# DLRM tower: embedding lookups, pairwise dot products and three dense layers

A Trainium2 kernel in raw Bass, and a series of changes to it. Each change is traced through the code, then its result is given.

The kernel takes the batch in chunks of 512 samples, four chunks for its 2048 output rows, and each chunk in four tiles of 128. Nineteen tables are gathered row by row with indirect DMAs from GpSimd, and seven are looked up by one-hot matmuls on the tensor engine. The tensor engine transposes the rows, forms each sample's feature products in `gram_bank`, turns them back through `cols_bank` and `pairs_bank`, and runs three dense layers, the first two with operands split into `hi` and `lo` parts. The scalar and vector engines evacuate PSUM: in `copy_products` the vector engine serves the even units from `gram_bank[0]` and the scalar engine the odd units from `gram_bank[1]`. Each engine runs its own stream, ordered against the others by semaphores, whose wait values inside the chunk loop grow with the chunk index `c`, and several PSUM banks and SBUF buffers are reused within a chunk.

## The inputs

The reference program's inputs, by name, type and shape:

~~~text
r_dense_features: float32 [2048, 128]
ids: int32 [2048, 26]
tbl_0: float32 [12500, 128]
tbl_1: float32 [1250, 128]
tbl_2: float32 [12500, 128]
tbl_3: float32 [125000, 128]
tbl_4: float32 [12500, 128]
tbl_5: float32 [12500, 128]
tbl_6: float32 [1000, 128]
tbl_7: float32 [1250, 128]
tbl_8: float32 [1250, 128]
tbl_9: float32 [1000, 128]
tbl_10: float32 [1250, 128]
tbl_11: float32 [12500, 128]
tbl_12: float32 [1250, 128]
tbl_13: float32 [12500, 128]
tbl_14: float32 [12500, 128]
tbl_15: float32 [1000, 128]
tbl_16: float32 [1000, 128]
tbl_17: float32 [1000, 128]
tbl_18: float32 [1000, 128]
tbl_19: float32 [12500, 128]
tbl_20: float32 [1000, 128]
tbl_21: float32 [1250, 128]
tbl_22: float32 [1000, 128]
tbl_23: float32 [1250, 128]
tbl_24: float32 [1250, 128]
tbl_25: float32 [1000, 128]
W_top1: float32 [607, 512]
b_top1: float32 [512]
W_top2: float32 [512, 256]
b_top2: float32 [256]
W_top3: float32 [256, 1]
~~~

## The kernel

This version passes the check below.

~~~python
from contextlib import ExitStack
import concourse.bass as bass
from concourse import mybir
F32 = mybir.dt.float32
F32R = mybir.dt.float32r
I32 = mybir.dt.int32
ALU = mybir.AluOpType
ACT = mybir.ActivationFunctionType
P = 128
LOOKED_UP = (6, 9, 15, 16, 17, 18, 20)
GATHERED = tuple(f for f in range(26) if f not in LOOKED_UP)
FEATURES = 1 + len(GATHERED) + len(LOOKED_UP)
ROWS = 1 + len(GATHERED)
LOOKUPS = len(LOOKED_UP)
PAIRS = FEATURES * (FEATURES - 1) // 2
LATER = FEATURES - 1
BANK = 512
TILES = 4
CHUNK = TILES * P
GROUP = 4
GROUPS = P // GROUP
TALL = GROUP * FEATURES
WIDE = GROUP * LATER
QUAD = 32
ACROSS = (GROUP - 1) * QUAD + QUAD - 4
TURN = BANK // P
TURNS = -(-ROWS // TURN)
UNIT_BANKS = 2
PER_BANK = BANK // WIDE
UNIT = UNIT_BANKS * PER_BANK
UNITS = GROUPS // UNIT
COLS_TURNS = -(-LATER // TURN)
K_PAIRS = 3
PK = PAIRS // K_PAIRS
K1 = 1 + K_PAIRS
K_ROWS = 8
HOTS = LOOKUPS * K_ROWS
H1_SLOTS = 2
HOT_SLOTS = 4
ID_SLOTS = 2
BLOCKS = {
    ("unit", 2, 0): 4, ("unit", 2, 1): 4, ("unit", 2, 2): 4, ("unit", 2, 3): 4,
    ("unit", 3, 0): 4, ("unit", 3, 1): 4, ("unit", 3, 2): 4, ("unit", 3, 3): 4,
    ("columns", 6): 4, ("pairs", 2): 4,
    ("layer1", 0): 4, ("layer1", 1): 4, ("layer1", 2): 4, ("layer1", 3): 4,
}
FIRST_HOTS = ("unit", 1, 2)
LATE = 4
assert sum(BLOCKS.values()) == HOTS and sum(n for step, n in BLOCKS.items() if step[0] == "unit") == LATE * K_ROWS
STEPS = ([("unit", t, u) for t in range(TILES) for u in range(UNITS)] + [("columns", g) for g in range(COLS_TURNS)]
         + [("pairs", k) for k in range(K_PAIRS)] + [("layer1", n) for n in range(4)])
LAYER2_AFTER = ((), (0,), (), (1, 2))
DMA = 16
def offset(row):
    return row * FEATURES - row * (row + 1) // 2
def turn_range(g):
    return g * TURN, min((g + 1) * TURN, ROWS)
def turns_before(u, awaited):
    if awaited and u >= UNITS - 1:
        return range(TURNS - 1, TURNS - 1 + (u == UNITS))
    return range(-(-u * TURNS // UNITS), min(-(-(u + 1) * TURNS // UNITS), TURNS))
def blocks_before(step):
    return sum(BLOCKS.get(before, 0) for before in STEPS[:STEPS.index(step)])
def blocks_after(*step):
    return range(blocks_before(step), blocks_before(step) + BLOCKS.get(step, 0))
def hots_after(*step):
    ahead = [min(n + HOT_SLOTS, HOTS) for n in (blocks_before(step), blocks_before(step) + BLOCKS.get(step, 0))]
    if STEPS.index(step) <= STEPS.index(FIRST_HOTS):
        return range(ahead[1] if step == FIRST_HOTS else 0)
    return range(ahead[0], ahead[1])
def dlrm_tower(nc, dense, ids, ids_t, tables, w1, b1, w2, b2, w3, out):
    B, D = dense.shape
    H1, H2 = w1.shape[1], w2.shape[1]
    N1, N2 = H1 // P, H2 // P
    chunks = B // CHUNK
    RK = tables[LOOKED_UP[0]].shape[0] // K_ROWS
    assert D == P and PK * K_PAIRS == PAIRS and B % CHUNK == 0
    assert all(tables[f].shape[0] == RK * K_ROWS for f in LOOKED_UP) and K_ROWS % HOT_SLOTS == 0
    first_pair, dense_again = D, D + PAIRS
    ALL_TURNS, ALL_UNITS = TILES * TURNS, TILES * UNITS
    COLS_STEPS = (-(-COLS_TURNS // 2), COLS_TURNS // 2)
    with ExitStack() as ctx:
        def sb(name, shape, dt=F32):
            return ctx.enter_context(nc.sbuf_tensor(name, shape, dt))
        def sem(name):
            return ctx.enter_context(nc.semaphore(name))
        ident = sb("ident", [P, P])
        w1_hi = sb("w1_hi", [P, K1, H1], F32R)
        w1_lo = sb("w1_lo", [P, K1, H1], F32R)
        w2_hi = sb("w2_hi", [P, N1, H2], F32R)
        w2_lo = sb("w2_lo", [P, N1, H2], F32R)
        w3_sb = sb("w3_sb", [P, N2])
        b1_sb = sb("b1_sb", [P, N1])
        b2_sb = sb("b2_sb", [P, N2])
        table_hi = sb("table_hi", [RK, LOOKUPS, K_ROWS, D], F32R)
        table_lo = sb("table_lo", [RK, LOOKUPS, K_ROWS, D], F32R)
        row_number = sb("row_number", [RK, K_ROWS])
        row_number_int = sb("row_number_int", [RK, K_ROWS], I32)
        index = sb("index", [P, TILES, 26], I32)
        rows = sb("rows", [P, TILES, ROWS, D])
        turned = sb("turned", [P, 2, GROUPS, TALL])
        table_ids = sb("table_ids", [RK, ID_SLOTS, CHUNK], I32)
        one_hot = sb("one_hot", [RK, HOT_SLOTS, CHUNK], F32R)
        looked_up = sb("looked_up", [P, LOOKUPS, CHUNK])
        input_hi = sb("input_hi", [P, K1, CHUNK], F32R)
        input_lo = sb("input_lo", [P, K1, CHUNK], F32R)
        gram = sb("gram", [P, TILES * GROUPS, LATER])
        h1_hi = sb("h1_hi", [P, H1_SLOTS, CHUNK], F32R)
        h1_lo = sb("h1_lo", [P, H1_SLOTS, CHUNK], F32R)
        h2 = sb("h2", [P, N2, CHUNK])
        pairs = turned[:, (TILES - 1) % 2].rearrange("p i f -> p (i f)")[:, 0:GROUP * PAIRS].rearrange("p (q f) -> p q f", q=GROUP)
        h1_whole = gram[:].rearrange("p a f -> p (a f)")[:, 0:N1 * CHUNK].rearrange("p (n b) -> p n b", n=N1)
        y = h2[0:1, 0, :]
        raw = [room[0:RK, n * K_ROWS * D:(n + 1) * K_ROWS * D]
               for room in (turned[:].rearrange("p a i f -> p (a i f)"), h2[:].rearrange("p n b -> p (n b)"))
               for n in range(room.shape[1] // (K_ROWS * D))][0:LOOKUPS]
        w1_raw = gram[:].rearrange("p a f -> p (a f)")[:, 0:(K1 + 1) * H1].rearrange("p (k n) -> p k n", k=K1 + 1)
        w2_raw = looked_up[:, LOOKUPS - 2:LOOKUPS].rearrange("p s b -> p (s b)")
        assert N1 * H2 == 2 * CHUNK
        turn_bank = [ctx.enter_context(nc.psum_tensor(f"turn_bank{i}", [P, TURN, P], F32)) for i in range(2)]
        gram_bank = [ctx.enter_context(nc.psum_tensor(f"gram_bank{i}", [P, UNIT_BANKS, BANK], F32)) for i in range(2)]
        late_bank = [ctx.enter_context(nc.psum_tensor(f"late_bank{i}", [P, BANK], F32)) for i in range(2)]
        ident_made = sem("ident_made")
        numbers_made = sem("numbers_made")
        numbers_ready = sem("numbers_ready")
        weights_loaded = sem("weights_loaded")
        table_loaded = [sem(f"table_loaded{s}") for s in range(LOOKUPS)]
        hi_made = sem("hi_made")
        lo_made = sem("lo_made")
        w1_merged = sem("w1_merged")
        w1_hi_made = sem("w1_hi_made")
        w1_lo_made = sem("w1_lo_made")
        w2_hi_made = sem("w2_hi_made")
        w2_lo_made = sem("w2_lo_made")
        index_loaded = [sem(f"index_loaded{t}") for t in range(TILES)]
        dense_loaded = [sem(f"dense_loaded{t}") for t in range(TILES)]
        ids_loaded = [sem(f"ids_loaded{s}") for s in range(LOOKUPS)]
        gathers_begun = sem("gathers_begun")
        gathered = [[sem(f"gathered{t}_{g}") for g in range(TURNS)] for t in range(TILES)]
        one_hot_made = sem("one_hot_made")
        one_hot_used = sem("one_hot_used")
        found_copied = sem("found_copied")
        found_placed = sem("found_placed")
        rows_turned = sem("rows_turned")
        rows_copied = sem("rows_copied")
        gram_done = sem("gram_done")
        gaps_cleared = sem("gaps_cleared")
        gram_copied = [sem(f"gram_copied{i}") for i in range(2)]
        cols_turned = sem("cols_turned")
        cols_copied = [sem(f"cols_copied{i}") for i in range(2)]
        pairs_turned = sem("pairs_turned")
        pairs_hi_made = sem("pairs_hi_made")
        pairs_split = sem("pairs_split")
        dense_hi_made = sem("dense_hi_made")
        dense_split = sem("dense_split")
        h1_summed = sem("h1_summed")
        h1_made = sem("h1_made")
        h1_hi_made = sem("h1_hi_made")
        h1_split = sem("h1_split")
        h1_used = sem("h1_used")
        h2_summed = sem("h2_summed")
        h2_made = sem("h2_made")
        y_summed = sem("y_summed")
        y_copied = sem("y_copied")
        stored = sem("stored")
        w1_rows = w1[first_pair:first_pair + PAIRS, :].rearrange("(k p) n -> p k n", p=PK)
        weight_loads = [
            (w1_raw[:, 0, :], w1[0:D, :]),
            (w1_raw[0:PK, 1:K1, :], w1_rows),
            (w1_raw[:, K1, :], w1[dense_again:dense_again + D, :]),
            (w2_raw.rearrange("p (k n) -> p k n", k=N1), w2.rearrange("(k p) n -> p k n", p=P)),
            (w3_sb[:], w3),
            (b1_sb[:], b1),
            (b2_sb[:], b2),
        ]
        index_tiles = ids.rearrange("(n p) f -> n p f", p=P)
        dense_tiles = dense.rearrange("(n p) d -> n p d", p=P)
        free_bank = [gram_bank[i][:, b, :] for b in range(UNIT_BANKS) for i in range(2)]
        whole_turn_bank = [turn_bank[i][:].rearrange("p f b -> p (f b)") for i in range(2)]
        cols_bank = [*whole_turn_bank, *free_bank, whole_turn_bank[0]]
        pairs_bank = free_bank[0:K_PAIRS]
        h1_bank = [late_bank[n % 2][:] for n in range(N1)]
        h2_bank = [free_bank[K_PAIRS], free_bank[0]]
        y_bank = late_bank[0][0:1, :]
        assert len(cols_bank) == COLS_TURNS and len(h2_bank) == N2 and len(LAYER2_AFTER) == N1
        def copy_products(engine, c, n):
            mine = int(engine is nc.scalar)
            copy = nc.scalar.copy if mine else nc.vector.tensor_copy
            engine.wait_ge(gram_done, c * ALL_UNITS + n + 1)
            of = gram_bank[mine][0:ACROSS, 0, 0:UNIT * LATER].rearrange("p (k f) -> p k f", k=UNIT)
            copy(gram[0:ACROSS, n * UNIT:(n + 1) * UNIT, :], of).then_inc(gram_copied[mine], 1)
        def copy_cols(engine, c, g):
            copy = nc.scalar.copy if g % 2 else nc.vector.tensor_copy
            if g < 2:
                engine.wait_ge(dense_split, (c + 2) * TILES)
            engine.wait_ge(cols_turned, c * COLS_TURNS + g + 1)
            for i in range(g * TURN, min((g + 1) * TURN, LATER)):
                of = cols_bank[g][:, i % TURN * P:(i % TURN + 1) * P].rearrange("p (q f) -> p q f", q=GROUP)
                last = copy(pairs[:, :, offset(i):offset(i + 1)], of[:, :, i + 1:FEATURES])
            last.then_inc(cols_copied[g % 2], 1)
        def found_bank(s):
            return late_bank[s % 2][:] if s < LATE else whole_turn_bank[(s + 1) % 2]
        def height(k):
            return P if k == 0 else PK
        block = ctx.enter_context(nc.Block())
        @block.sync
        def _(sp):
            def load_tile(c, t):
                sp.wait_ge(rows_copied, c * ALL_TURNS + (t + 1) * TURNS)
                of = bass.ds(c * TILES + t, 1)
                sp.dma_start(index[:, t, :], index_tiles[of].rearrange("n p f -> p (n f)")).then_inc(index_loaded[t], DMA)
                sp.dma_start(rows[:, t, 0, :], dense_tiles[of].rearrange("n p d -> p (n d)")).then_inc(dense_loaded[t], DMA)
            def load_ids(c, s):
                if s >= ID_SLOTS:
                    sp.wait_ge(one_hot_made, c * HOTS + (s - ID_SLOTS + 1) * K_ROWS)
                sp.dma_start(table_ids[:, s % ID_SLOTS, :],
                             ids_t[LOOKED_UP[s], bass.ds(c * CHUNK, CHUNK)].partition_broadcast(RK)).then_inc(ids_loaded[s], DMA)
            def store(c):
                sp.wait_ge(y_copied, c + 2)
                sp.dma_start(out[bass.ds(c * CHUNK, CHUNK), :].rearrange("b n -> n b"), y).then_inc(stored, DMA)
            load_tile(0, 0)
            for s in range(LOOKUPS):
                sp.dma_start(raw[s], tables[LOOKED_UP[s]].rearrange("(p k) d -> p (k d)", k=K_ROWS)).then_inc(table_loaded[s], DMA)
                if s < ID_SLOTS:
                    load_ids(0, s)
                if s == 2:
                    load_tile(0, 1)
            load_ids(0, ID_SLOTS)
            for to, of in weight_loads:
                sp.dma_start(to, of).then_inc(weights_loaded, DMA)
            for s in range(ID_SLOTS + 1, LOOKUPS):
                load_ids(0, s)
            for t in range(2, TILES):
                load_tile(0, t)
            with sp.Fori(1, chunks) as c:
                load_tile(c, 0)
                sp.wait_ge(one_hot_made, c * HOTS)
                for s in range(ID_SLOTS):
                    load_ids(c, s)
                load_tile(c, 1)
                load_tile(c, 2)
                load_ids(c, ID_SLOTS)
                load_tile(c, 3)
                for s in range(ID_SLOTS + 1, LOOKUPS):
                    load_ids(c, s)
                store(c - 1)
            store(chunks - 1)
            sp.wait_ge(stored, (chunks + 1) * DMA)
        @block.gpsimd
        def _(pool):
            pool.memset(ident[:], 0.0).then_inc(ident_made, 1)
            pool.iota(row_number_int[:], pattern=[[1, K_ROWS]], base=0, channel_multiplier=K_ROWS).then_inc(numbers_made, 1)
            pool.wait_ge(ident_made, 1)
            pool.affine_select(out=ident[:], in_=ident[:], compare_op=ALU.not_equal, fill=1.0, base=0,
                               pattern=[[-1, P]], channel_multiplier=1).then_inc(ident_made, 1)
            with pool.Fori(0, chunks) as c:
                for t in range(TILES):
                    pool.wait_ge(index_loaded[t], (c + 1) * DMA)
                    pool.sem_inc(gathers_begun, 1)
                    for n, f in enumerate(GATHERED):
                        pool.indirect_dma_start(
                            out=rows[:, t, n + 1, :], out_offset=None, in_=tables[f],
                            in_offset=bass.IndirectOffsetOnAxis(ap=index[:, t, f:f + 1], axis=0),
                        ).then_inc(gathered[t][(n + 1) // TURN], DMA)
        @block.tensor
        def _(pe):
            def look_up(c, blocks):
                for n in blocks:
                    s, k = divmod(n, K_ROWS)
                    if k == 0 and s >= LATE:
                        pe.wait_ge(rows_copied, (c + 1) * ALL_TURNS)
                    if k == 0 and s >= 2:
                        pe.wait_ge(found_copied, (c + 1) * LOOKUPS + s - 1)
                    pe.wait_ge(one_hot_made, c * HOTS + n + 1)
                    hot = one_hot[:, n % HOT_SLOTS, :]
                    bank = found_bank(s)
                    pe.matmul(bank, table_hi[:, s, k, :], hot, start=k == 0, stop=False)
                    pe.matmul(bank, table_lo[:, s, k, :], hot, start=False, stop=k == K_ROWS - 1).then_inc(one_hot_used, 1)
            def turn_rows(c, t, turns):
                for g in turns:
                    n = t * TURNS + g
                    f0, f1 = turn_range(g)
                    if g == 0:
                        pe.wait_ge(dense_loaded[t], (c + 1) * DMA)
                        pe.wait_ge(found_copied, (c + 2) * LOOKUPS)
                    pe.wait_ge(gathered[t][g], (c + 1) * DMA * (f1 - f0 - (g == 0)))
                    pe.wait_ge(rows_copied, (c + 1) * ALL_TURNS + n - 1)
                    for f in range(f0, f1):
                        last = pe.transpose(turn_bank[n % 2][:, f - f0, :], rows[:, t, f, :], ident[:])
                    last.then_inc(rows_turned, 1)
            def products(c, t, u):
                if u == 0:
                    pe.wait_ge(rows_copied, (c + 1) * ALL_TURNS + (t + 1) * TURNS)
                    pe.wait_ge(found_placed, (c + 1) * TILES + t + 1)
                n = t * UNITS + u
                pe.wait_ge(gram_copied[n % 2], (c + 1) * (ALL_UNITS // 2) + n // 2)
                for k in range(UNIT):
                    for q in range(GROUP):
                        sample = turned[:, t % 2, u * UNIT + k, q * FEATURES:(q + 1) * FEATURES]
                        last = pe.matmul(gram_bank[n % 2][q * QUAD:q * QUAD + FEATURES, 0, k * LATER:(k + 1) * LATER],
                                         sample, sample[:, 0:LATER], start=True, stop=True)
                last.then_inc(gram_done, 1)
            def turn_products(c, g):
                if g == 0:
                    for i in range(2):
                        pe.wait_ge(gram_copied[i], (c + 2) * (ALL_UNITS // 2))
                if g == COLS_TURNS - 1:
                    pe.wait_ge(cols_copied[0], c * COLS_STEPS[0] + 1)
                for i in range(g * TURN, min((g + 1) * TURN, LATER)):
                    last = pe.transpose(cols_bank[g][:, i % TURN * P:i % TURN * P + ACROSS], gram[0:ACROSS, :, i],
                                        ident[0:ACROSS, 0:ACROSS])
                last.then_inc(cols_turned, 1)
            def turn_pairs(c, k):
                if k == 0:
                    for i in range(2):
                        pe.wait_ge(cols_copied[i], (c + 1) * COLS_STEPS[i])
                to = pairs_bank[k][0:PK, :].rearrange("p (t q i) -> p q t i", q=GROUP, i=GROUPS)
                for q in range(GROUP):
                    last = pe.transpose(to[:, q], pairs[:, q, k * PK:(k + 1) * PK], ident[:])
                last.then_inc(pairs_turned, 1)
            def add_layer1(c, n, k):
                p, cols = height(k), slice(n * P, (n + 1) * P)
                for w, x in ((w1_hi, input_hi), (w1_hi, input_lo), (w1_lo, input_hi)):
                    last = pe.matmul(h1_bank[n], w[0:p, k, cols], x[0:p, k, :],
                                     start=k == 0 and x is input_hi and w is w1_hi, stop=k == K1 - 1 and w is w1_lo)
                return last
            def dense_ahead(c, n, more):
                if n == 0:
                    pe.wait_ge(dense_split, (c + 2) * TILES)
                    pe.wait_ge(y_copied, c + 1)
                if more:
                    pe.wait_ge(found_copied, (c + 2) * LOOKUPS + LATE - 1 + n)
                add_layer1(c, n, 0)
            def layer1(c, n):
                if n >= 2:
                    pe.wait_ge(h1_made, (c + 1) * N1 + n - 1)
                for k in range(int(n < 2), K1):
                    if n == 0:
                        pe.wait_ge(pairs_split, c * K_PAIRS + k)
                    last = add_layer1(c, n, k)
                last.then_inc(h1_summed, 1)
            def layer2(c, k):
                pe.wait_ge(h1_split, c * N1 + k + 1)
                for n in range(N2):
                    for w, x in ((w2_hi, h1_hi), (w2_hi, h1_lo), (w2_lo, h1_hi)):
                        last = pe.matmul(h2_bank[n], w[:, k, n * P:(n + 1) * P], x[:, k % H1_SLOTS, :],
                                         start=k == 0 and x is h1_hi and w is w2_hi, stop=k == N1 - 1 and w is w2_lo)
                    if k == N1 - 1:
                        last.then_inc(h2_summed, 1)
                    elif n == N2 - 1:
                        last.then_inc(h1_used, 1)
            def layer3(c):
                for k in range(N2):
                    pe.wait_ge(h2_made, (c + 1) * N2 + k + 1)
                    last = pe.matmul(y_bank, w3_sb[:, k:k + 1], h2[:, k, :], start=k == 0, stop=k == N2 - 1)
                last.then_inc(y_summed, 1)
            def work_off(c, more):
                for t in range(TILES):
                    awaited = not more and t == TILES - 2
                    for u in range(UNITS):
                        if t + 1 < TILES:
                            turn_rows(c, t + 1, turns_before(u, awaited))
                        products(c, t, u)
                        if more:
                            if blocks_before(("unit", t, u)) == 0:
                                pe.wait_ge(y_copied, c + 1)
                            look_up(c + 1, blocks_after("unit", t, u))
                    if awaited:
                        turn_rows(c, t + 1, turns_before(UNITS, awaited))
                dense_ahead(c, 0, more)
                for g in range(COLS_TURNS):
                    turn_products(c, g)
                    if more:
                        if g == COLS_TURNS - 1:
                            pe.wait_ge(cols_copied[1], c * COLS_STEPS[1] + 1)
                        look_up(c + 1, blocks_after("columns", g))
                for k in range(K_PAIRS):
                    turn_pairs(c, k)
                    if more:
                        look_up(c + 1, blocks_after("pairs", k))
                dense_ahead(c, 1, more)
                for n in range(N1):
                    layer1(c, n)
                    if more:
                        look_up(c + 1, blocks_after("layer1", n))
                    for k in LAYER2_AFTER[n]:
                        layer2(c, k)
                if more:
                    turn_rows(c + 1, 0, range(0, 2))
                layer2(c, N1 - 1)
                if more:
                    turn_rows(c + 1, 0, range(2, TURNS))
                layer3(c)
            for s in range(LOOKUPS):
                pe.wait_ge(lo_made, s + 1)
                look_up(0, range(s * K_ROWS, (s + 1) * K_ROWS))
            pe.wait_ge(ident_made, 2)
            pe.wait_ge(gaps_cleared, 2)
            turn_rows(0, 0, range(TURNS))
            pe.wait_ge(weights_loaded, len(weight_loads) * DMA)
            pe.wait_ge(w1_lo_made, K1)
            pe.wait_ge(w2_lo_made, 1)
            with pe.Fori(0, chunks - 1) as c:
                work_off(c, True)
            work_off(chunks - 1, False)
        @block.scalar
        def _(act):
            def copy_found(c, blocks):
                for n in blocks:
                    s = n // K_ROWS
                    if n == 0:
                        act.wait_ge(found_placed, (c + 1) * TILES)
                    if n % K_ROWS == K_ROWS - 1:
                        act.wait_ge(one_hot_used, (c + 1) * HOTS + n + 1)
                        bank = found_bank(s)
                        nc.scalar.copy(looked_up[:, s, :], bank).then_inc(found_copied, 1)
            def copy_rows(c, t, turns):
                for g in turns:
                    n = t * TURNS + g
                    if g == 0:
                        act.wait_ge(dense_split, (c + 1) * TILES + t - 1)
                    act.wait_ge(rows_turned, c * ALL_TURNS + n + 1)
                    f0, f1 = turn_range(g)
                    to = turned[:, t % 2].rearrange("p i (q f) -> p f q i", q=GROUP)
                    of = turn_bank[n % 2][:, 0:f1 - f0, :].rearrange("p f (q i) -> p f q i", q=GROUP)
                    nc.scalar.copy(to[:, f0:f1], of).then_inc(rows_copied, 1)
            def copy_pairs(c, k):
                act.wait_ge(pairs_turned, c * K_PAIRS + k + 1)
                nc.scalar.copy(input_hi[0:PK, 1 + k, :], pairs_bank[k][0:PK, :]).then_inc(pairs_hi_made, 1)
            def relu1(c, n):
                act.wait_ge(h1_summed, c * N1 + n + 1)
                nc.scalar.activation(h1_whole[:, n, :], h1_bank[n], ACT.Relu,
                                     bias=b1_sb[:, n:n + 1]).then_inc(h1_made, 1)
            def relu2(c, n):
                if n == 0:
                    act.wait_ge(stored, (c + 1) * DMA)
                act.wait_ge(h2_summed, c * N2 + n + 1)
                nc.scalar.activation(h2[:, n, :], h2_bank[n], ACT.Relu,
                                     bias=b2_sb[:, n:n + 1]).then_inc(h2_made, 1)
            def copy_output(c):
                act.wait_ge(y_summed, c + 1)
                nc.scalar.copy(y, y_bank).then_inc(y_copied, 1)
            def work_off(c, more):
                for t in range(TILES):
                    awaited = not more and t == TILES - 2
                    for u in range(UNITS):
                        if t + 1 < TILES:
                            copy_rows(c, t + 1, turns_before(u, awaited))
                        if u % 2:
                            copy_products(act, c, t * UNITS + u)
                        if more:
                            copy_found(c + 1, blocks_after("unit", t, u))
                    if awaited:
                        copy_rows(c, t + 1, turns_before(UNITS, awaited))
                for g in range(COLS_TURNS):
                    if g % 2:
                        copy_cols(act, c, g)
                    if more:
                        copy_found(c + 1, blocks_after("columns", g))
                for k in range(K_PAIRS):
                    copy_pairs(c, k)
                    if more:
                        copy_found(c + 1, blocks_after("pairs", k))
                for n in range(N1):
                    relu1(c, n)
                    if more:
                        copy_found(c + 1, blocks_after("layer1", n))
                if more:
                    copy_rows(c + 1, 0, range(0, 2))
                for n in range(N2):
                    relu2(c, n)
                if more:
                    copy_rows(c + 1, 0, range(2, TURNS))
                copy_output(c)
            act.sem_inc(rows_copied, ALL_TURNS)
            act.sem_inc(found_copied, LOOKUPS)
            act.sem_inc(found_placed, TILES)
            act.sem_inc(gram_copied[1], ALL_UNITS // 2)
            act.sem_inc(h1_made, N1)
            act.sem_inc(h2_made, N2)
            act.sem_inc(y_copied, 1)
            act.sem_inc(stored, DMA)
            for s in range(LOOKUPS):
                act.wait_ge(table_loaded[s], DMA)
                nc.scalar.copy(table_hi[:, s].rearrange("p k d -> p (k d)"), raw[s]).then_inc(hi_made, 1)
            for s in range(LOOKUPS):
                if s == LOOKUPS - 2:
                    act.wait_ge(w2_lo_made, 1)
                copy_found(0, range(s * K_ROWS, (s + 1) * K_ROWS))
                if s == LOOKUPS - 3:
                    act.wait_ge(w1_merged, 1)
                    nc.scalar.copy(w2_hi[:].rearrange("p k n -> p (k n)"), w2_raw).then_inc(w2_hi_made, 1)
                    for k in range(K1):
                        nc.scalar.copy(w1_hi[0:height(k), k], w1_raw[0:height(k), k]).then_inc(w1_hi_made, 1)
            act.wait_ge(lo_made, LOOKUPS)
            act.wait_ge(w1_lo_made, K1)
            copy_rows(0, 0, range(TURNS))
            with act.Fori(0, chunks - 1) as c:
                work_off(c, True)
            work_off(chunks - 1, False)
        @block.vector
        def _(dve):
            def one_hots(c, blocks):
                for n in blocks:
                    s, k = divmod(n, K_ROWS)
                    if k == 0:
                        dve.wait_ge(ids_loaded[s], (c + 1) * DMA)
                    dve.wait_ge(one_hot_used, (c + 1) * HOTS + n - HOT_SLOTS + 1)
                    nc.vector.tensor_tensor(one_hot[:, n % HOT_SLOTS, :], table_ids[:, s % ID_SLOTS, :],
                                            row_number[:, k:k + 1].broadcast_to([RK, CHUNK]), ALU.is_equal).then_inc(one_hot_made, 1)
            def copy(to, of):
                return nc.vector.tensor_tensor(to, of, of, ALU.max)
            def place_found(c, t):
                dve.wait_ge(found_copied, (c + 2) * LOOKUPS)
                if t >= 2:
                    dve.wait_ge(gram_done, c * ALL_UNITS + (t - 1) * UNITS)
                to = turned[:, t % 2].rearrange("p i (q f) -> p f q i", q=GROUP)[:, ROWS:FEATURES]
                of = looked_up[:, :, t * P:(t + 1) * P].rearrange("p s (q i) -> p s q i", q=GROUP)
                copy(to, of).then_inc(found_placed, 1)
            def split_dense(c, t):
                samples = slice(t * P, (t + 1) * P)
                dense_t = turned[:, t % 2].rearrange("p i (q f) -> p f q i", q=GROUP)[:, 0]
                hi, lo = (part[:, 0, samples].rearrange("p (q i) -> p q i", q=GROUP) for part in (input_hi, input_lo))
                copy(hi, dense_t).then_inc(dense_hi_made, 1)
                dve.wait_ge(dense_hi_made, c * TILES + t + 1)
                nc.vector.tensor_tensor(lo, dense_t, hi.bitcast(F32), ALU.subtract).then_inc(dense_split, 1)
            def split_pairs(c, k):
                dve.wait_ge(pairs_hi_made, c * K_PAIRS + k + 1)
                nc.vector.tensor_tensor(input_lo[0:PK, 1 + k, :], pairs_bank[k][0:PK, :],
                                        input_hi[0:PK, 1 + k, :].bitcast(F32), ALU.subtract).then_inc(pairs_split, 1)
            def split_h1(c, n, more):
                if n >= H1_SLOTS:
                    dve.wait_ge(h1_used, c * (N1 - 1) + n - H1_SLOTS + 1)
                dve.wait_ge(h1_made, (c + 1) * N1 + n + 1)
                of_whole = copy if more else nc.vector.tensor_copy
                of_whole(h1_hi[:, n % H1_SLOTS, :], h1_whole[:, n, :]).then_inc(h1_hi_made, 1)
                dve.wait_ge(h1_hi_made, c * N1 + n + 1)
                nc.vector.tensor_tensor(h1_lo[:, n % H1_SLOTS, :], h1_whole[:, n, :],
                                        h1_hi[:, n % H1_SLOTS, :].bitcast(F32), ALU.subtract).then_inc(h1_split, 1)
            def work_off(c, more):
                place_found(c, 0)
                place_found(c, 1)
                for t in range(TILES):
                    for u in range(UNITS):
                        if u % 2 == 0:
                            copy_products(dve, c, t * UNITS + u)
                        if u == 0 and 0 < t < TILES - 1:
                            place_found(c, t + 1)
                        if u + 1 == UNITS:
                            split_dense(c, t)
                        if more:
                            one_hots(c + 1, hots_after("unit", t, u))
                for g in range(COLS_TURNS):
                    if g % 2 == 0:
                        copy_cols(dve, c, g)
                    if more:
                        one_hots(c + 1, hots_after("columns", g))
                for k in range(K_PAIRS):
                    split_pairs(c, k)
                    if more:
                        one_hots(c + 1, hots_after("pairs", k))
                for n in range(N1):
                    if more:
                        one_hots(c + 1, hots_after("layer1", n))
                    split_h1(c, n, more)
            dve.sem_inc(gram_copied[0], ALL_UNITS // 2)
            dve.sem_inc(one_hot_used, HOTS)
            dve.sem_inc(dense_split, TILES)
            for i in range(2):
                nc.vector.memset(gram_bank[i][:, 0, 0:UNIT * WIDE // GROUP], 0.0).then_inc(gaps_cleared, 1)
            dve.wait_ge(numbers_made, 1)
            nc.vector.tensor_copy(row_number[:], row_number_int[:]).then_inc(numbers_ready, 1)
            dve.wait_ge(numbers_ready, 1)
            one_hots(0, range(HOT_SLOTS))
            for s in range(LOOKUPS):
                dve.wait_ge(hi_made, s + 1)
                nc.vector.tensor_tensor(table_lo[:, s].rearrange("p k d -> p (k d)"), raw[s],
                                        table_hi[:, s].rearrange("p k d -> p (k d)").bitcast(F32), ALU.subtract).then_inc(lo_made, 1)
                one_hots(0, range(max(HOT_SLOTS, s * K_ROWS), (s + 1) * K_ROWS))
                if s == LOOKUPS - 3:
                    dve.wait_ge(weights_loaded, len(weight_loads) * DMA)
                    nc.vector.tensor_tensor(w1_raw[:, 0], w1_raw[:, 0], w1_raw[:, K1], ALU.add).then_inc(w1_merged, 1)
                if s == LOOKUPS - 1:
                    dve.wait_ge(w2_hi_made, 1)
                    nc.vector.tensor_tensor(w2_lo[:].rearrange("p k n -> p (k n)"), w2_raw,
                                            w2_hi[:].rearrange("p k n -> p (k n)").bitcast(F32), ALU.subtract).then_inc(w2_lo_made, 1)
                    for k in range(K1):
                        dve.wait_ge(w1_hi_made, k + 1)
                        nc.vector.tensor_tensor(w1_lo[0:height(k), k], w1_raw[0:height(k), k],
                                                w1_hi[0:height(k), k].bitcast(F32), ALU.subtract).then_inc(w1_lo_made, 1)
            dve.wait_ge(w1_lo_made, K1)
            dve.wait_ge(lo_made, LOOKUPS)
            with dve.Fori(0, chunks - 1) as c:
                work_off(c, True)
            work_off(chunks - 1, False)
_TABLES = [f"tbl_{i}" for i in range(26)]
_INS = ["r_dense_features", "ids", *_TABLES, "W_top1", "b_top1", "W_top2", "b_top2", "W_top3"]
_BY_PARTITION = ("b_top1", "b_top2", "W_top3")
def _rows_by_slot(d):
    at = {}
    for a in range(FEATURES):
        for b in range(a + 1, FEATURES):
            at[a, b] = d + len(at)
    table = [0] + [1 + f for f in GATHERED + LOOKED_UP]
    order = [at[tuple(sorted((table[a], table[b])))] for a in range(FEATURES) for b in range(a + 1, FEATURES)]
    return list(range(d)) + order + list(range(d + PAIRS, d + PAIRS + d))
def kernel(**inputs):
    import numpy as _np
    import concourse.bacc as _bacc
    from concourse import mybir as _mybir
    from concourse.bass_utils import run_bass_kernel_spmd as _run
    nc = _bacc.Bacc("TRN2", target_bir_lowering=False, num_devices=1, dynamic_dma_scratch_size=8192)
    given = {name: _np.asarray(inputs[name]) for name in _INS}
    for name in _BY_PARTITION:
        given[name] = given[name].reshape(-1, P).T
    given["W_top1"] = given["W_top1"][_rows_by_slot(given["r_dense_features"].shape[1])]
    given["ids_by_table"] = given["ids"].T
    arrays, args = {}, {}
    for name, a in given.items():
        a = _np.ascontiguousarray(a)
        arrays[f"in_{name}_dram"] = a
        args[name] = nc.dram_tensor(f"in_{name}_dram", a.shape, _mybir.dt.from_np(a.dtype), kind="ExternalInput").ap()
    shape = (given["r_dense_features"].shape[0], 1)
    out = nc.dram_tensor("out_0_dram", shape, F32, kind="ExternalOutput").ap()
    dlrm_tower(nc, args["r_dense_features"], args["ids"], args["ids_by_table"], [args[n] for n in _TABLES],
               args["W_top1"], args["b_top1"], args["W_top2"], args["b_top2"], args["W_top3"], out)
    r = _run(nc, [arrays], core_ids=[0])
    return r.results[0]["out_0_dram"]
~~~

## The check

Each version is built for the chip and then run in the instruction-level simulator with its race detector on. The run must end, and the outputs must be finite and agree with the reference within bounds. A version can fail by a data race (a PSUM bank conflict among them), a semaphore race, a deadlock, NaN or inf, wrong values, a read of memory that it has not written, or a refusal by the build. The simulator fills memory that was never written with NaN and refuses most reads of bytes that still belong to an earlier tile.

## Change 1, to the kernel above

~~~diff
--- before.py
+++ after.py
@@ -96,10 +96,10 @@
         table_lo = sb("table_lo", [RK, LOOKUPS, K_ROWS, D], F32R)
         row_number = sb("row_number", [RK, K_ROWS])
         row_number_int = sb("row_number_int", [RK, K_ROWS], I32)
-        index = sb("index", [P, TILES, 26], I32)
+        index = sb("index", [P, chunks * TILES, 26], I32)
         rows = sb("rows", [P, TILES, ROWS, D])
         turned = sb("turned", [P, 2, GROUPS, TALL])
-        table_ids = sb("table_ids", [RK, ID_SLOTS, CHUNK], I32)
+        table_ids = sb("table_ids", [P, ID_SLOTS, CHUNK], I32)
         one_hot = sb("one_hot", [RK, HOT_SLOTS, CHUNK], F32R)
         looked_up = sb("looked_up", [P, LOOKUPS, CHUNK])
         input_hi = sb("input_hi", [P, K1, CHUNK], F32R)
@@ -125,6 +125,7 @@
         numbers_ready = sem("numbers_ready")
         weights_loaded = sem("weights_loaded")
         table_loaded = [sem(f"table_loaded{s}") for s in range(LOOKUPS)]
+        table_rest_loaded = [sem(f"table_rest_loaded{s}") for s in range(LOOKUPS)]
         hi_made = sem("hi_made")
         lo_made = sem("lo_made")
         w1_merged = sem("w1_merged")
~~~

The change gives `index` room for `chunks * TILES` tiles, puts `table_ids` on `P` partitions in place of `RK`, and declares `LOOKUPS` new semaphores, `table_rest_loaded`, that nothing uses. Two things are to be checked: whether the partition counts of `table_ids[:, ...]` agree with its `RK`-row load and with `one_hot`, and whether all SBUF tensors still fit in a partition with the larger `index`.

`load_ids` fills `table_ids[:, s % ID_SLOTS, :]` from `partition_broadcast(RK)`, and `one_hot` and `row_number` keep `RK` partitions. With `P` partitions the counts agree only where `RK` is 128. The bytes per partition stay at `ID_SLOTS * CHUNK` int32, 4096. All `sb(...)` calls run before the first instruction is issued, so the room is settled before any partition count is compared.

The Trainium skill's page "SBUF — State Buffer" gives 224 KiB, 229376 bytes, per partition. `dynamic_dma_scratch_size=8192` leaves 221184. The asserts fix `N1` at 4 and `H2` at 256, so `H1` is 512 and `N2` is 2.

The tensors ahead of `index` take 82528 bytes, and those from `rows` to `h1_lo` take 133120. `index` took 4 * 26 * 4 = 416 bytes. The batch is an input: with the 2048 rows stated above `chunks` is 4, and it takes 1664. That makes 217312, so at most 3872 bytes remain for the last tensor, `h2`, which needs 2 * 512 * 4 = 4096. The allocation of `h2` fails.

Verdict: the build refuses it.

Result: the version was refused by the build.

~~~text
AssertionError: ran out of SBUF while allocating tensor h2 (dt.float32[128, 2, 512]); need 4096B, have 3648B (base=225696, top=229344)
  line 626, in kernel: dlrm_tower(nc, args["r_dense_features"], args["ids"], args["ids_by_table"], [args[n] for n in _TABLES],
  line 110, in dlrm_tower: h2 = sb("h2", [P, N2, CHUNK])
  line 84, in sb: return ctx.enter_context(nc.sbuf_tensor(name, shape, dt))
~~~

## Change 2, to the kernel above

~~~diff
--- before.py
+++ after.py
@@ -21,8 +21,10 @@
 GROUPS = P // GROUP
 TALL = GROUP * FEATURES
 WIDE = GROUP * LATER
-QUAD = 32
-ACROSS = (GROUP - 1) * QUAD + QUAD - 4
+HALF = 64
+HALF_TALL, HALF_WIDE = GROUP // 2 * FEATURES, GROUP // 2 * LATER
+ACROSS = HALF + HALF_TALL
+SECOND, FIRST = [slice(0, ACROSS)], [slice(h * HALF, h * HALF + FEATURES) for h in range(2)]
 TURN = BANK // P
 TURNS = -(-ROWS // TURN)
 UNIT_BANKS = 2
@@ -145,6 +147,7 @@
         rows_copied = sem("rows_copied")
         gram_done = sem("gram_done")
         gaps_cleared = sem("gaps_cleared")
+        second_copied = [sem(f"second_copied{i}") for i in range(2)]
         gram_copied = [sem(f"gram_copied{i}") for i in range(2)]
         cols_turned = sem("cols_turned")
         cols_copied = [sem(f"cols_copied{i}") for i in range(2)]
@@ -187,16 +190,23 @@
             mine = int(engine is nc.scalar)
             copy = nc.scalar.copy if mine else nc.vector.tensor_copy
             engine.wait_ge(gram_done, c * ALL_UNITS + n + 1)
-            of = gram_bank[mine][0:ACROSS, 0, 0:UNIT * LATER].rearrange("p (k f) -> p k f", k=UNIT)
-            copy(gram[0:ACROSS, n * UNIT:(n + 1) * UNIT, :], of).then_inc(gram_copied[mine], 1)
+            of = gram_bank[mine][:, 0, 0:UNIT * HALF_WIDE].rearrange("p (k r f) -> p r k f", k=UNIT, r=GROUP // 2)
+            to = gram[:, n * UNIT:(n + 1) * UNIT, :]
+            for rows_of in SECOND:
+                copy(to[rows_of], of[rows_of, 1]).then_inc(second_copied[mine], 1)
+            engine.wait_ge(second_copied[mine], c * ALL_UNITS // 2 + n // 2 + 1)
+            for rows_of in FIRST:
+                last = copy(to[rows_of], of[rows_of, 0])
+            last.then_inc(gram_copied[mine], 1)
         def copy_cols(engine, c, g):
             copy = nc.scalar.copy if g % 2 else nc.vector.tensor_copy
             if g < 2:
                 engine.wait_ge(dense_split, (c + 2) * TILES)
             engine.wait_ge(cols_turned, c * COLS_TURNS + g + 1)
             for i in range(g * TURN, min((g + 1) * TURN, LATER)):
-                of = cols_bank[g][:, i % TURN * P:(i % TURN + 1) * P].rearrange("p (q f) -> p q f", q=GROUP)
-                last = copy(pairs[:, :, offset(i):offset(i + 1)], of[:, :, i + 1:FEATURES])
+                of = cols_bank[g][:, i % TURN * P:(i % TURN + 1) * P].rearrange("p (h f) -> p h f", h=2)[:, :, 0:HALF_TALL]
+                of = of.rearrange("p h (r f) -> p h r f", f=FEATURES)[:, :, :, i + 1:FEATURES]
+                last = copy(pairs[:, :, offset(i):offset(i + 1)].rearrange("p (h r) f -> p h r f", h=2), of)
             last.then_inc(cols_copied[g % 2], 1)
         def found_bank(s):
             return late_bank[s % 2][:] if s < LATE else whole_turn_bank[(s + 1) % 2]
@@ -295,10 +305,11 @@
                 n = t * UNITS + u
                 pe.wait_ge(gram_copied[n % 2], (c + 1) * (ALL_UNITS // 2) + n // 2)
                 for k in range(UNIT):
-                    for q in range(GROUP):
-                        sample = turned[:, t % 2, u * UNIT + k, q * FEATURES:(q + 1) * FEATURES]
-                        last = pe.matmul(gram_bank[n % 2][q * QUAD:q * QUAD + FEATURES, 0, k * LATER:(k + 1) * LATER],
-                                         sample, sample[:, 0:LATER], start=True, stop=True)
+                    for h in range(2):
+                        two = turned[:, t % 2, u * UNIT + k, h * HALF_TALL:(h + 1) * HALF_TALL]
+                        last = pe.matmul(gram_bank[n % 2][h * HALF:h * HALF + HALF_TALL, 0, k * HALF_WIDE:(k + 1) * HALF_WIDE],
+                                         two, two.rearrange("p (r f) -> p r f", f=FEATURES)[:, :, 0:LATER],
+                                         start=True, stop=True)
                 last.then_inc(gram_done, 1)
             def turn_products(c, g):
                 if g == 0:
@@ -567,7 +578,7 @@
             dve.sem_inc(one_hot_used, HOTS)
             dve.sem_inc(dense_split, TILES)
             for i in range(2):
-                nc.vector.memset(gram_bank[i][:, 0, 0:UNIT * WIDE // GROUP], 0.0).then_inc(gaps_cleared, 1)
+                nc.vector.memset(gram_bank[i][:, 0, 0:UNIT * HALF_WIDE], 0.0).then_inc(gaps_cleared, 1)
             dve.wait_ge(numbers_made, 1)
             nc.vector.tensor_copy(row_number[:], row_number_int[:]).then_inc(numbers_ready, 1)
             dve.wait_ge(numbers_ready, 1)
~~~

The change computes two samples per matmul on 64-partition halves, and `copy_products` takes the wanted blocks in three copies, `SECOND` over rows `0:ACROSS` and then the two of `FIRST`. Two things are to be checked: whether `second_copied` makes the `FIRST` copy land in `gram` after the `SECOND` copy it overwrites, and whether every `gram_bank` element read in rows 54 to 63 has been written.

`SECOND` is one copy of the `r` = 1 columns into rows 0 to 117 of `gram`. `FIRST` is two copies of the `r` = 0 columns into rows 0 to 26 and 64 to 90. Each engine serves 8 of the 16 units of a chunk, so the `SECOND` copy of unit `n` is increment `c * 8 + n // 2 + 1` of `second_copied[mine]`, exactly the value waited for before `FIRST`. The overwritten rows therefore end with samples 0 and 2, while rows 27 to 53 and 91 to 117 keep samples 1 and 3. `gram_copied` is raised only on the last `FIRST` copy.

The matmuls write rows 0 to 53 and 64 to 117, columns 0 to 415 (8 * 52). Rows 54 to 63 are written by the memset, `UNIT * HALF_WIDE` = 416 columns on all partitions, and `pe.wait_ge(gaps_cleared, 2)` stands before the first products. The copies wait on `gram_done`, so they follow it. These rows become columns 54 to 63 of a transposed block, and `copy_cols` keeps only `0:HALF_TALL`, 54 of each 64 columns. Nothing unwritten is read, and the gap reaches no pair.

Verdict: it passes the check.

Result: the version passed the check.

## Change 3, on top of change 2

~~~diff
--- before.py
+++ after.py
@@ -578,7 +578,7 @@
             dve.sem_inc(one_hot_used, HOTS)
             dve.sem_inc(dense_split, TILES)
             for i in range(2):
-                nc.vector.memset(gram_bank[i][:, 0, 0:UNIT * HALF_WIDE], 0.0).then_inc(gaps_cleared, 1)
+                nc.vector.memset(gram_bank[i][:, 0, 0:UNIT * WIDE // GROUP], 0.0).then_inc(gaps_cleared, 1)
             dve.wait_ge(numbers_made, 1)
             nc.vector.tensor_copy(row_number[:], row_number_int[:]).then_inc(numbers_ready, 1)
             dve.wait_ge(numbers_ready, 1)
~~~

The change narrows the starting memset of each `gram_bank` from `UNIT * HALF_WIDE` columns to `UNIT * WIDE // GROUP`. Two things are to be checked: whether the memset reaches every column that the `SECOND` copy reads in the rows no matmul writes, and whether what those rows of `gram` hold stays out of the results when `turn_products` transposes rows `0:ACROSS`.

`UNIT * WIDE // GROUP` is 8 * 104 // 4 = 208, so the memset writes columns 0 to 207. The matmuls write rows 0 to 53 and 64 to 117 over 8 * 52 = 416 columns, leaving rows 54 to 63 to the memset alone. The `SECOND` copy reads rows 0 to 117 and, for each `k`, columns `k * 52 + 26` to `k * 52 + 51`. For `k` = 4 to 7 these lie between 234 and 415, past the memset.

Before the first products nothing else writes `gram_bank`: the opening lookups use `late_bank` and the turn banks. Unit 0 of chunk 0 goes to `gram_bank[0]`, and the vector engine's `SECOND` copy reads 10 rows by 104 columns there that were never written. The run stops at that read.

Those rows would become columns 54 to 63 of each transposed block, which `[:, :, 0:HALF_TALL]` drops. By the Trainium skill's page "PSUM — Partial Sum Buffer", a chip would hold zeros or an earlier kernel's data there. Finite leftovers would do no harm, since `ident` is zero off its diagonal.

Verdict: it reads memory that it has not written, or goes out of bounds.

Result: the version read memory that it had not written, or went out of bounds.

~~~text
RuntimeError: Attempt to read data for psum tensor gram_bank0 (id: 3) accessed memory that's partially uninitialized
~~~

## Change 4, to the kernel above

~~~diff
--- before.py
+++ after.py
@@ -195,7 +195,7 @@
                 engine.wait_ge(dense_split, (c + 2) * TILES)
             engine.wait_ge(cols_turned, c * COLS_TURNS + g + 1)
             for i in range(g * TURN, min((g + 1) * TURN, LATER)):
-                of = cols_bank[g][:, i % TURN * P:(i % TURN + 1) * P].rearrange("p (q f) -> p q f", q=GROUP)
+                of = cols_bank[g][:, i % TURN * P:i % TURN * P + TALL].rearrange("p (q f) -> p q f", q=GROUP)
                 last = copy(pairs[:, :, offset(i):offset(i + 1)], of[:, :, i + 1:FEATURES])
             last.then_inc(cols_copied[g % 2], 1)
         def found_bank(s):
~~~

The change makes `copy_cols` split the first `TALL` columns of each transposed block into four samples, in place of all `P` columns. Two things are to be checked: whether the start of sample `q` in that split is the column where `turn_products` leaves sample `q`, and whether every column that `copy_cols` reads from `cols_bank` has been written by the transposes.

`products` puts sample `q` at rows `q * QUAD` to `q * QUAD + 26` of `gram_bank`, and `copy_products` keeps those rows in `gram`. `turn_products` transposes rows 0 to 123, so sample `q` starts at column 0, 32, 64 or 96 of its block. The new slice has `TALL` = 108 columns, and `q=GROUP` cuts it into parts of 27 that start at 0, 27, 54 and 81. Only sample 0 starts in the right place; the others start 5, 10 and 15 columns early.

For sample 1, feature `f` is now taken from column 27 + `f` in place of 32 + `f`. With `i` = 0, `f` = 1 to 4 come from columns 28 to 31, the gap between samples, and `f` = 5 comes from column 32, which is feature 0's product with itself. Samples 2 and 3 also take in columns of the sample before them.

Every column read is below 108, and the transposes write 124, so no unwritten element is touched. Three of every four samples enter layer 1 with misplaced pair products, and the outputs are wrong.

Verdict: it gives wrong values.

Result: the version gave wrong values.

~~~text
output 0 (2048, 1): relative error 5.307e+00 (under 2e-2 is asked for); farthest at (1366, 0): -3.3024044036865234 for 0.4124760031700134
~~~

## Change 5, on top of change 2

~~~diff
--- before.py
+++ after.py
@@ -204,9 +204,8 @@
                 engine.wait_ge(dense_split, (c + 2) * TILES)
             engine.wait_ge(cols_turned, c * COLS_TURNS + g + 1)
             for i in range(g * TURN, min((g + 1) * TURN, LATER)):
-                of = cols_bank[g][:, i % TURN * P:(i % TURN + 1) * P].rearrange("p (h f) -> p h f", h=2)[:, :, 0:HALF_TALL]
-                of = of.rearrange("p h (r f) -> p h r f", f=FEATURES)[:, :, :, i + 1:FEATURES]
-                last = copy(pairs[:, :, offset(i):offset(i + 1)].rearrange("p (h r) f -> p h r f", h=2), of)
+                of = cols_bank[g][:, i % TURN * P:(i % TURN + 1) * P].rearrange("p (q f) -> p q f", q=GROUP)
+                last = copy(pairs[:, :, offset(i):offset(i + 1)], of[:, :, i + 1:FEATURES])
             last.then_inc(cols_copied[g % 2], 1)
         def found_bank(s):
             return late_bank[s % 2][:] if s < LATE else whole_turn_bank[(s + 1) % 2]
~~~

The change makes `copy_cols` split each `P`-column block of `cols_bank` into four equal parts, one per sample, in place of two halves of two samples. Two things are to be checked: whether all columns read lie within the `ACROSS` columns that `turn_products` writes, and whether each part starts where the products and `gram` place that sample.

`turn_products` writes `ACROSS` = 118 columns, 0 to 117, of each 128-column block. The new split has parts of 32, and `of[:, :, i + 1:FEATURES]` reads up to column 96 + 26 = 122 in the last part. Columns 118 to 122 are read for every `i` up to 21, and no transpose of `turn_products` writes them.

What they hold depends on the bank. `cols_bank[0]` and `cols_bank[1]` are turn banks, already filled over all 512 columns by `turn_rows`. `cols_bank[3]` is the first bank of `gram_bank[1]`, where the memset covered columns 0 to 415. That reaches the holes of blocks 0 to 2, but block 3, `i` = 15, needs columns 502 to 506. In chunk 0 nothing has written them, so the scalar engine's copy reads unwritten `gram_bank[1]`. `cols_bank[2]`, in `gram_bank[0]`, has the same hole at `i` = 11 for the vector engine; no line orders these two copies, and either is fatal.

The starts are a second fault: samples 1 and 3 lie at columns 27 and 91 but are read from 32 and 96. That would show only in the final outputs, after these reads.

Verdict: it reads memory that it has not written, or goes out of bounds.

Result: the version read memory that it had not written, or went out of bounds.

~~~text
RuntimeError: Attempt to read data for psum tensor gram_bank1 (id: 4) accessed memory that's partially uninitialized
~~~

## Change 6, to the kernel above

~~~diff
--- before.py
+++ after.py
@@ -395,7 +395,6 @@
                 pe.wait_ge(lo_made, s + 1)
                 look_up(0, range(s * K_ROWS, (s + 1) * K_ROWS))
             pe.wait_ge(ident_made, 2)
-            pe.wait_ge(gaps_cleared, 2)
             turn_rows(0, 0, range(TURNS))
             pe.wait_ge(weights_loaded, len(weight_loads) * DMA)
             pe.wait_ge(w1_lo_made, K1)
~~~

The change removes the tensor engine's wait on `gaps_cleared`, which the two starting memsets of `gram_bank` still increment. Two things are to be checked: whether the remaining waits on the vector engine, such as `lo_made` and `one_hot_made`, order both memsets before the first matmul of `products`, and whether the scalar engine's first read of `gram_bank[1]` in `copy_products` is ordered after its memset.

The two memsets are the vector engine's first data instructions. Behind them in its stream come the `row_number` copy, 56 one-hots, 7 `table_lo` subtractions, the `w1_raw` sum, the `w2_lo` subtraction and 4 `w1_lo` subtractions: 70 instructions. The tensor engine still runs `pe.wait_ge(w1_lo_made, K1)` before its loop, and the fourth increment comes from the last of the 70. The vector engine's queue is strict FIFO, and that increment is attached to a data instruction behind both memsets, so the wait for it covers them too, however many instructions stand between. Both memsets have therefore landed before the first matmul of `products`. `turn_rows`, which follows the removed line, writes only `turn_bank`.

The scalar engine first reads `gram_bank[1]` in unit 1, after `gram_done` reaches 2. The tensor engine raises that behind its own `w1_lo_made` wait. The scalar engine also executes `act.wait_ge(w1_lo_made, K1)` before `copy_rows(0, 0, range(TURNS))`. Rows 27 to 31, 59 to 63, 91 to 95 and 123, which until then only the memset fills, are thus written before the read. `gaps_cleared` reaches 2 with no waiter, and nothing depends on it.

Verdict: it passes the check.

Result: the version passed the check.

## Change 7, on top of change 6

~~~diff
--- before.py
+++ after.py
@@ -21,8 +21,7 @@
 GROUPS = P // GROUP
 TALL = GROUP * FEATURES
 WIDE = GROUP * LATER
-QUAD = 32
-ACROSS = (GROUP - 1) * QUAD + QUAD - 4
+PARTS = [slice(64 if q * FEATURES >= 64 else 0, (q + 1) * FEATURES) for q in range(GROUP)]
 TURN = BANK // P
 TURNS = -(-ROWS // TURN)
 UNIT_BANKS = 2
@@ -144,7 +143,7 @@
         rows_turned = sem("rows_turned")
         rows_copied = sem("rows_copied")
         gram_done = sem("gram_done")
-        gaps_cleared = sem("gaps_cleared")
+        part_copied = [sem(f"part_copied{i}") for i in range(2)]
         gram_copied = [sem(f"gram_copied{i}") for i in range(2)]
         cols_turned = sem("cols_turned")
         cols_copied = [sem(f"cols_copied{i}") for i in range(2)]
@@ -187,15 +186,22 @@
             mine = int(engine is nc.scalar)
             copy = nc.scalar.copy if mine else nc.vector.tensor_copy
             engine.wait_ge(gram_done, c * ALL_UNITS + n + 1)
-            of = gram_bank[mine][0:ACROSS, 0, 0:UNIT * LATER].rearrange("p (k f) -> p k f", k=UNIT)
-            copy(gram[0:ACROSS, n * UNIT:(n + 1) * UNIT, :], of).then_inc(gram_copied[mine], 1)
+            for q in reversed(range(GROUP)):
+                of = gram_bank[mine][PARTS[q], :, 0:PER_BANK * WIDE].rearrange(
+                    "p b (k q f) -> p b k q f", k=PER_BANK, q=GROUP)[:, :, :, q]
+                to = gram[PARTS[q], n * UNIT:(n + 1) * UNIT, :].rearrange("p (b k) f -> p b k f", b=UNIT_BANKS)
+                last = copy(to, of)
+                if q > 0:
+                    last.then_inc(part_copied[mine], 1)
+                    engine.wait_ge(part_copied[mine], (c * ALL_UNITS // 2 + n // 2) * (GROUP - 1) + GROUP - q)
+            last.then_inc(gram_copied[mine], 1)
         def copy_cols(engine, c, g):
             copy = nc.scalar.copy if g % 2 else nc.vector.tensor_copy
             if g < 2:
                 engine.wait_ge(dense_split, (c + 2) * TILES)
             engine.wait_ge(cols_turned, c * COLS_TURNS + g + 1)
             for i in range(g * TURN, min((g + 1) * TURN, LATER)):
-                of = cols_bank[g][:, i % TURN * P:(i % TURN + 1) * P].rearrange("p (q f) -> p q f", q=GROUP)
+                of = cols_bank[g][:, i % TURN * P:i % TURN * P + TALL].rearrange("p (q f) -> p q f", q=GROUP)
                 last = copy(pairs[:, :, offset(i):offset(i + 1)], of[:, :, i + 1:FEATURES])
             last.then_inc(cols_copied[g % 2], 1)
         def found_bank(s):
@@ -295,10 +301,11 @@
                 n = t * UNITS + u
                 pe.wait_ge(gram_copied[n % 2], (c + 1) * (ALL_UNITS // 2) + n // 2)
                 for k in range(UNIT):
-                    for q in range(GROUP):
-                        sample = turned[:, t % 2, u * UNIT + k, q * FEATURES:(q + 1) * FEATURES]
-                        last = pe.matmul(gram_bank[n % 2][q * QUAD:q * QUAD + FEATURES, 0, k * LATER:(k + 1) * LATER],
-                                         sample, sample[:, 0:LATER], start=True, stop=True)
+                    bank, col = k // PER_BANK, k % PER_BANK * WIDE
+                    group = turned[:, t % 2, u * UNIT + k]
+                    last = pe.matmul(gram_bank[n % 2][0:TALL, bank, col:col + WIDE], group,
+                                     group.rearrange("p (q f) -> p q f", q=GROUP)[:, :, 0:LATER],
+                                     start=True, stop=True)
                 last.then_inc(gram_done, 1)
             def turn_products(c, g):
                 if g == 0:
@@ -307,8 +314,8 @@
                 if g == COLS_TURNS - 1:
                     pe.wait_ge(cols_copied[0], c * COLS_STEPS[0] + 1)
                 for i in range(g * TURN, min((g + 1) * TURN, LATER)):
-                    last = pe.transpose(cols_bank[g][:, i % TURN * P:i % TURN * P + ACROSS], gram[0:ACROSS, :, i],
-                                        ident[0:ACROSS, 0:ACROSS])
+                    last = pe.transpose(cols_bank[g][:, i % TURN * P:i % TURN * P + TALL], gram[0:TALL, :, i],
+                                        ident[0:TALL, 0:TALL])
                 last.then_inc(cols_turned, 1)
             def turn_pairs(c, k):
                 if k == 0:
@@ -565,8 +572,6 @@
             dve.sem_inc(gram_copied[0], ALL_UNITS // 2)
             dve.sem_inc(one_hot_used, HOTS)
             dve.sem_inc(dense_split, TILES)
-            for i in range(2):
-                nc.vector.memset(gram_bank[i][:, 0, 0:UNIT * WIDE // GROUP], 0.0).then_inc(gaps_cleared, 1)
             dve.wait_ge(numbers_made, 1)
             nc.vector.tensor_copy(row_number[:], row_number_int[:]).then_inc(numbers_ready, 1)
             dve.wait_ge(numbers_ready, 1)
~~~

The change computes four samples per matmul into both banks of `gram_bank`, copies the wanted blocks in four overlapping copies over `PARTS`, and drops the memsets. Two things are to be checked: whether the `PARTS` copies, ordered by `part_copied`, leave each sample's own block in its rows of `gram`, and whether readers of `pairs_bank` and `h2_bank` finish before `products` writes the second banks.

`PARTS` holds rows 0:27, 0:54, 0:81 and 64:108. The loop copies `q` = 3, 2, 1, 0: part 2 overwrites rows 64 to 80, part 1 rows 0 to 53 and part 0 rows 0 to 26, which leaves sample `q` in rows `27 * q` to `27 * q + 26`. Each unit raises `part_copied[mine]` three times, and the waits ask for the earlier units' total plus `GROUP - q`, 1, 2 and 3, so every copy is complete before the next overlaps it. The matmuls write rows 0 to 107 and columns 0 to 415 of both banks, all that is read; transposes and `copy_cols` use the same 108 columns.

The second banks also serve `cols_bank[4]`, `cols_bank[5]`, `pairs_bank[2]` and `h2_bank[0]`. `turn_pairs` waits for both `cols_copied`. `layer1(c, 0)` waits for `pairs_split` up to `c * 3 + 3`, and each split follows `pairs_hi_made`, so both readers are done. `layer3` waits for `h2_made` up to `(c + 1) * N2 + 2`, covering both `relu2` reads. All three precede the next chunk's `products` in the tensor engine's stream.

Verdict: it passes the check.

Result: the version passed the check.
